# A change to a kernel

A Trainium2 kernel in raw Bass. Each change is traced through the code before it is run; then its result is given, and at the end why.

## The inputs

The reference program's inputs, by name, type and shape:

~~~text
x: float32 [8, 128, 512]
itok_B_9_3973: int32 [8]
condB_codebook: float32 [8]
L0_cond_conv_w: float32 [1, 1, 5]
L0_ffn_w_gate: float32 [1376, 512]
L0_ffn_w_up: float32 [1376, 512]
L0_ffn_w_down: float32 [512, 1376]
L1_cond_weight: float32 [512, 512]
L1_cond_scale_log: float32 [512, 4, 1]
L1_cond_lora_A: float32 [64, 512]
L1_cond_lora_B: float32 [512, 64]
L1_ffn_W_base: float32 [512, 512]
L1_ffn_b_base: float32 [512]
L1_ffn_lora_A: float32 [16, 8, 512]
L1_ffn_lora_B: float32 [16, 512, 8]
L1_ffn_router_W: float32 [16, 512]
L1_ffn_router_b: float32 [16]
L1_ffn_domain_prior: float32 [16]
L1_ffn_active: int32 [4]
~~~

## The kernel

This version passes the check below. Parts that the changes do not touch are left out, as marked.

~~~python
from contextlib import ExitStack
import concourse.bass as bass
from concourse import mybir
F32 = mybir.dt.float32
F32R = mybir.dt.float32r
BF16 = mybir.dt.bfloat16
I16 = mybir.dt.int16
I32 = mybir.dt.int32
ALU = mybir.AluOpType
ACT = mybir.ActivationFunctionType
AX = mybir.AxisListType
P = 128
NB, E, H = 8, 128, 512
F = 1376
KH = H // P
KF = -(-F // P)
FL = F - (KF - 1) * P
CHUNKS = [(0, 464), (464, 464), (928, 448)]
NC = len(CHUNKS)
NCB = 8
NT = NCB - 1
GROUP = 128
RANK0 = 64
LORA0_FACTOR = 32.0 / RANK0
NE, NACT, RK = 16, 4, 8
ZC = NACT * RK
ZL = ZC + NACT
MC = H + ZL
ZS = 3 * ZC + 2
TAPS = 5
SMALL = NCB + TAPS + NB + NACT
NW = float(F * H)
QMAX = 127.0
EPS = 1e-5
ROUND = 1.5 * 2 ** 23
WARM_UP = 3
ROW_BLOCKS = (0, 2, 1, 3)
DOWN_PARTS = [(0, 3, P), (3, 3, P), (6, 2, P), (8, 2, P), (KF - 1, 1, FL)]
def build(nc, x, small, w_gate_t, w_up_t, w_down_t, cond_w, scale_log, lora0, w_base_t, b_base,
          lora1, router, out):
    with ExitStack() as ctx:
        def sb(name, shape, dt=F32):
            return ctx.enter_context(nc.sbuf_tensor(name, shape, dt))
        def sem(name):
            return ctx.enter_context(nc.semaphore(name))
        bank = [ctx.enter_context(nc.psum_tensor(f"bank{i}", [P, 512], F32)) for i in range(8)]
        bank_hT = [bank[0][:].bitcast(BF16), bank[1][:].bitcast(BF16)]
        bank_down = bank[2]
        bank_xT = bank[3][:].bitcast(BF16)
        bank_zt = [bank[3], bank[1]]
        bank_zr = bank[0]
        bank_zs = [bank[3], bank[1]]
        bank_m = [bank[7], bank[6], bank[0], bank[1]]
        bank_ms = bank[2]
        bank_delta = bank[0:4]
        bank_cb = bank[4:8]
        bank_sel = bank[0]
        bank_b = bank[1]
        bank_conv = bank[3][:, 0:NB]
        bank_total = [bank[3][:, NB:NB + KH], bank[5][:, 0:KH], bank[1][:, 0:len(DOWN_PARTS)]]
        bank_warm = bank[7]
        bank_g = [bank[4], bank[6]]
        bank_u = [bank[5], bank[7]]
        bank_y = [bank[i] for i in (4, 5, 6, 7, 2, 0, 4, 5)]
        xs = sb("xs", [P, NB, H])
        raw = [sb("raw_gate_down", [P, KF * H]), sb("raw_up", [P, KH * F])]
        raw_gate = raw[0][:, 0:KH * F].rearrange("p (k f) -> p k f", k=KH)
        raw_up = raw[1][:, :].rearrange("p (k f) -> p k f", k=KH)
        raw_down = raw[0][:, :].rearrange("p (j h) -> p j h", j=KF)
        cond = sb("cond", [P, KH, H])
        wbt = sb("wbt", [P, KH, H])
# ... lines 72 to 136 left out
        s_u = sb("s_u", [P, NB])
        wsum = sb("wsum", [P, 3, len(DOWN_PARTS)])
        wtot = sb("wtot", [P, 3])
        wscale = sb("wscale", [P, 3])
# ... lines 141 to 143 left out
        tern_u = sb("tern_u", [P, KH, F], BF16)
        tern_d = sb("tern_d", [P, KF, H], BF16)
        junk_a = tern_d[:].rearrange("p j h -> p (j h)")[:, 0:4 * H]
        tern_i = sb("tern_i", [P, 2, KH * CHUNKS[0][1]], I16)
        xq_i = lora_sb[:, 0, :].bitcast(I16).rearrange("p (i h) -> p i h", i=2)
# ... lines 149 to 154 left out
        h_b = raw[1][:, 3 * F:4 * F].bitcast(BF16).rearrange("p (i f) -> p i f", i=2)
        hmax = sb("hmax", [P, 2, NC])
        hred = sb("hred", [P, NB])
        harow = sb("harow", [P, NB])
        hrec = sb("hrec", [P, NB])
        hq = sb("hq", [P, NB])
        s_d = sb("s_d", [P, NB])
        h_t = delta[:].rearrange("p k h -> p (k h)")[:, 0:KF * P].bitcast(BF16)\
            .rearrange("p (i j e) -> p i j e", i=2, j=KF)
        ms_t = delta[0:ZL, 0, :]
        m_h = sb("m_h", [P, KH, MC], F32R)
# ... lines 166 to 184 left out
        ld_up = [sem(f"ld_up{k}") for k in range(KH)]
        ld_down = [sem(f"ld_down{i}") for i in range(len(DOWN_PARTS))]
        stored = sem("stored")
        iota_done = sem("iota_done")
# ... lines 189 to 215 left out
        cl_done = sem("cl_done")
        qx_done = sem("qx_done")
        xf_done = sem("xf_done")
        band_done = sem("band_done")
# ... lines 220 to 243 left out
        hb_done = sem("hb_done")
        ht_ps = sem("ht_ps")
        ht_done = sem("ht_done")
        down_ps = sem("down_ps")
        x1_done = sem("x1_done")
        x1t_ps = sem("x1t_ps")
# ... lines 250 to 255 left out
        ex_done = sem("ex_done")
        zs_done = sem("zs_done")
        zt_ps = sem("zt_ps")
        zt_done = sem("zt_done")
# ... lines 260 to 262 left out
        def chunk_no(b, c):
            return NC * b + c
        block = ctx.enter_context(nc.Block())
        @block.sync
        def _(sp):
# ... lines 268 to 280 left out
            for k in range(KH):
                sp.dma_start(raw_up[:, k, :], up_v[:, k, :]).then_inc(ld_up[k], 16)
            sp.wait_ge(tern_out, NC)
            for i, (j0, n, rows) in enumerate(DOWN_PARTS):
                src = w_down_t[j0 * P:j0 * P + (n - 1) * P + rows, :].rearrange("(j p) h -> p j h", p=rows)
                sp.dma_start(raw_down[0:rows, j0:j0 + n, :], src).then_inc(ld_down[i], 16)
            for b in range(NB):
                sp.wait_ge(res_done, b + 1)
# ... lines 289 to 291 left out
        def _(pool):
# ... lines 293 to 310 left out
                v = cond[:, k, :].rearrange("p (g i) -> p g i", g=KH)
                pool.tensor_tensor(v, v, scl_inv[:, k, :].unsqueeze(2).broadcast_to([P, KH, GROUP]),
                                   ALU.mult).then_inc(norm_done, 1)
            pool.wait_ge(ch_done, 1)
            pool.tensor_tensor(m_l[:, :, 0:H], wbt[:], m_h[:, :, 0:H].bitcast(F32), ALU.subtract)\
                .then_inc(cl_done, 1)
            pool.wait_ge(delta_done, KH)
            for k in range(0, KH, 2):
                pool.wait_ge(value_done, k + 1)
                pool.tensor_tensor(cond[:, k, :], cond[:, k, :], delta[:, k, :], ALU.add).then_inc(weff_even, 1)
            pool.wait_ge(ld_small, 16)
            pool.tensor_scalar(band[:], diff[:], -2.0, cw[:, 0:1], ALU.is_equal, ALU.mult).then_inc(band_step, 1)
            for i in range(1, TAPS):
                pool.tensor_scalar(band_t[:], diff[:], float(i - 2), cw[:, i:i + 1], ALU.is_equal,
                                   ALU.mult).then_inc(band_step, 1)
                pool.wait_ge(band_step, 2 * i)
                pool.tensor_tensor(band[:], band[:], band_t[:], ALU.add)\
                    .then_inc(band_step if i < TAPS - 1 else band_done, 1)
                if i < TAPS - 1:
                    pool.wait_ge(band_step, 2 * i + 1)
            pool.wait_ge(qx_done, 2)
            pool.wait_ge(xq_done, 2)
            for b in range(2, NB):
                if b >= 3:
                    pool.wait_ge(xq_done, b)
                pool.tensor_scalar(junk[:], xs[:, b, :], gate[:, b:b + 1], qx[:, b:b + 1],
                                   ALU.mult, ALU.mult).then_inc(xf_done, 1)
                pool.wait_ge(xf_done, b - 1)
                pool.wait_ge(xt_ps, b - 1)
                pool.tensor_scalar(xq_b[:, b % 2, :], junk[:], ROUND, ROUND, ALU.add,
                                   ALU.subtract).then_inc(xq_done, 1)
        @block.scalar
        def _(act):
            act.dma_start(small_sb[:], small.partition_broadcast(P)).then_inc(ld_small, 16)
            act.dma_start(lora_sb[0:RANK0, :, :], lora0).then_inc(ld_lora, 16)
            act.dma_start(slog[:], scale_log).then_inc(ld_slog, 16)
            act.wait_ge(iota_done, 3)
            act.activation(table_use[:], part[:], ACT.Exp, scale=0.0)
            act.wait_ge(ld_lora, 16)
            act.activation(lora_a, lora_a, ACT.Copy, scale=LORA0_FACTOR).then_inc(lora_scaled, 1)
            def diagonals(i):
                act.activation(diag_h[:, i, :], ident[:], ACT.Copy,
                               scale=step_h[:, i:i + 1].bitcast(F32)).then_inc(diag_done, 1)
                act.activation(diag_l[:, i, :], ident[:], ACT.Copy, scale=step_l[:, i:i + 1]).then_inc(diag_done, 1)
            act.wait_ge(ident_done, 2)
            act.wait_ge(step_done, 1)
# ... lines 357 to 360 left out
            for k in range(KH):
                act.wait_ge(norm_step, k + 1)
                act.activation(delta[:, k, :], bank_delta[k][:], ACT.Copy).then_inc(delta_done, 1)
            for i in range(2, NT):
                diagonals(i)
            act.wait_ge(ld_wbase, 16)
            act.activation(m_h[:, :, 0:H], wbt[:], ACT.Copy).then_inc(ch_done, 1)
            def weight_sum(i, k, src, rows=P):
                n = src.shape[1] * (src.shape[2] if len(src.shape) > 2 else 1)
                dst = junk_a[0:rows, 0:n]
                if k > 0:
                    act.wait_ge(wsum_done[i], k)
                elif i > 0:
                    act.wait_ge(wsum_done[i - 1], KH)
                if len(src.shape) > 2:
                    dst = dst.rearrange("p (j h) -> p j h", j=src.shape[1])
                act.activation(dst, src, ACT.Abs, accum_out=wsum[0:rows, i, k:k + 1]).then_inc(wsum_done[i], 1)
            act.wait_ge(eps_done, 1)
            for k in range(KH):
                act.wait_ge(ld_gate[k], 16)
                weight_sum(0, k, raw_gate[:, k, :])
            def weight_sum_up(k):
                act.wait_ge(ld_up[k], 16)
                weight_sum(1, k, raw_up[:, k, :])
            def rounded_chunk(i, c):
                n = i * NC + c
                f0, w = CHUNKS[c]
                act.wait_ge(winv_done, i + 1)
                if n >= 2:
                    act.wait_ge(tern_out, n - 1)
                src = (raw_gate, raw_up)[i]
                act.activation(tern_i[:, n % 2, 0:KH * w].rearrange("p (k f) -> p k f", k=KH),
                               src[:, :, f0:f0 + w], ACT.Copy, scale=winv[:, i:i + 1]).then_inc(tern_int, 1)
            weight_sum_up(0)
            for n, k in enumerate(ROW_BLOCKS):
                act.wait_ge(*((weff_even, k // 2 + 1) if k % 2 == 0 else (weff_odd, k // 2 + 1)))
                act.activation(w_h[:, k, :], cond[:, k, :], ACT.Copy).then_inc(wh_done, 1)
            for k in range(1, KH):
                weight_sum_up(k)
            rounded_chunk(0, 1)
            act.wait_ge(b_ps, 1)
            act.wait_ge(rows_done, 5)
            act.activation(b_full[:], bank_b[0:ZS, :], ACT.Copy, scale=two_row[0:ZS, :]).then_inc(b_full_done, 1)
            rounded_chunk(1, 0)
            act.wait_ge(conv_ps, 1)
# ... lines 406 to 410 left out
            for k in range(KH):
                act.activation(m_h[:, k, 0:H], bank_m[k][:], ACT.Copy).then_inc(mh_done, 1)
            act.wait_ge(mst_ps, 1)
            act.activation(ms_t, bank_ms[0:ZL, :], ACT.Copy).then_inc(mst_done, 1)
            def weight_sum_down(i):
                j0, n, rows = DOWN_PARTS[i]
                act.wait_ge(ld_down[i], 16)
                weight_sum(2, i, raw_down[0:rows, j0:j0 + n, :], rows)
            def rounded_down(i):
                j0, n, rows = DOWN_PARTS[i]
                act.wait_ge(winv_done, 3)
                act.wait_ge(tern_out, 2 * NC + max(i - 1, 0))
                act.activation(tern_i[0:rows, 0, 0:n * H].rearrange("p (k f) -> p k f", k=n),
                               raw_down[0:rows, j0:j0 + n, :], ACT.Copy,
                               scale=winv[0:rows, 2:3]).then_inc(tern_int, 1)
            def x_evacuate(b):
                act.wait_ge(xt_ps, b + 1)
                if b >= 2:
                    act.wait_ge(gu_ps, NC * (b - 1))
                act.activation(xq_t[:, b % 2, :, :], bank_xT[:, 0:H].rearrange("p (k e) -> p k e", k=KH),
                               ACT.Copy).then_inc(xt_done, 1)
            def silu_chunk(b, c):
                n = chunk_no(b, c)
                w = CHUNKS[c][1]
                act.wait_ge(gu_ps, n + 1)
                if n >= 2:
                    act.wait_ge(hmul_done, n - 1)
                act.activation(silu[:, n % 2, 0:w], bank_g[n % 2][:, 0:w], ACT.Silu,
                               scale=s_g[:, b:b + 1]).then_inc(silu_done, 1)
            def hidden_round(b):
                act.wait_ge(hscale_done, b + 1)
                if b >= 2:
                    act.wait_ge(hb_done, b - 1)
                act.activation(h_i[:, b % 2, :], hbuf[b % 2], ACT.Copy,
                               scale=hq[:, b:b + 1]).then_inc(hint_done, 1)
            def hidden_evacuate(b):
                for half, (j0, j1) in enumerate(((0, 6), (6, KF - 1))):
                    act.wait_ge(ht_ps, 2 * b + half + 1)
                    if b >= 2 and half == 0:
                        act.wait_ge(down_ps, b - 1)
                    src = bank_hT[half]
                    if half == 1:
                        act.activation(h_t[0:FL, b % 2, KF - 1, :], src[0:FL, (j1 - j0) * P:(j1 - j0 + 1) * P],
                                       ACT.Copy).then_inc(ht_done, 1)
                    act.activation(h_t[:, b % 2, j0:j1, :],
                                   src[:, 0:(j1 - j0) * P].rearrange("p (j e) -> p j e", e=P),
                                   ACT.Copy).then_inc(ht_done, 1)
            def x1_high(b):
                act.wait_ge(x1t_ps, b + 1)
                act.activation(x1t_h[:, b, :, :], bank_down[:].rearrange("p (k e) -> p k e", k=KH),
                               ACT.Copy).then_inc(x1h_done, 1)
            weight_sum_down(0)
            x_evacuate(0)
            weight_sum_down(1)
            for b in range(NB + 2):
                if b < NB:
                    silu_chunk(b, 0)
                if b >= 2:
                    x1_high(b - 2)
                if b == 0:
                    weight_sum_down(2)
                    act.wait_ge(folds_ps, 1)
                    act.activation(m_h[:, :, H:MC], bank_ms[:, 0:KH * ZL].rearrange("p (k c) -> p k c", k=KH),
                                   ACT.Copy).then_inc(mh_done, 1)
                if b == 1:
                    rounded_down(0)
                    rounded_down(2)
                    rounded_down(4)
                if b < NB:
                    silu_chunk(b, 1)
                if 1 <= b <= NB:
                    hidden_evacuate(b - 1)
                if b + 1 < NB:
                    x_evacuate(b + 1)
                if b == 0:
                    weight_sum_down(3)
                if b < NB:
                    silu_chunk(b, 2)
                if b == 0:
                    weight_sum_down(4)
                if b < NB:
                    hidden_round(b)
            for half in range(2):
                act.wait_ge(zlt_ps, half + 1)
                act.activation(zlt[:, 4 * half * P:4 * (half + 1) * P], bank_zt[half][0:ZL, :],
                               ACT.Copy).then_inc(zlt_done, 1)
            act.wait_ge(lmax_done, 1)
            act.activation(ex[:], lg[:], ACT.Exp).then_inc(ex_done, 1)
            for i in range(2):
                act.wait_ge(zt_ps, i + 1)
                act.activation(zt[:, 4 * i:4 * i + 4, :], bank_zs[i][0:ZS, :].rearrange("p (b e) -> p b e", b=4),
                               ACT.Copy).then_inc(zt_done, 1)
        @block.tensor
        def _(pe):
            def keep_clock(n):
                for i in range(n):
                    pe.matmul(bank_warm[:], ident[:], t_iota[:], start=True, stop=True)
            pe.wait_ge(ident_done, 2)
            pe.wait_ge(iota_done, 6)
            keep_clock(WARM_UP)
            pe.wait_ge(lora_scaled, 1)
            for k in range(KH):
                pe.matmul(bank_delta[k][:], lora_bt[:, k * P:(k + 1) * P], lora_a,
                          start=True, stop=True).then_inc(delta_ps, 1)
            keep_clock(WARM_UP)
            def weight_total(i, dst, parts):
                pe.wait_ge(wsum_done[i], parts)
                pe.matmul(dst, ones[:], wsum[:, i, 0:parts], start=True, stop=True).then_inc(wtot_ps, 1)
            def selection(k):
# ... lines 520 to 522 left out
                if k < KH:
                    pe.matmul(bank_sel[:, k * ZL:k * ZL + ZC], l1a[:, k * P:(k + 1) * P], sel_er[:, 0:ZC],
                              start=True, stop=True)
                    pe.matmul(bank_sel[:, k * ZL + ZC:(k + 1) * ZL], rw[:, k * P:(k + 1) * P], sel_e[:],
                              start=True, stop=True)
                else:
                    for i in range(2):
                        mm = pe.matmul(bank_sel[:, KH * ZL + i * NACT:KH * ZL + (i + 1) * NACT], pr_bc[:, i, :],
# ... lines 531 to 550 left out
            def conv():
                pe.wait_ge(band_done, 1)
                pe.wait_ge(ymean_done, 1)
                pe.wait_ge(wtot_read, 1)
                pe.matmul(bank_conv, band[:], ymean[:], start=True, stop=True).then_inc(conv_ps, 1)
            def x_transposes(b):
                pe.wait_ge(xq_done, b + 1)
                pe.wait_ge(ident_done, 2)
                if b == 0:
                    pe.wait_ge(yexp_done, 1)
                else:
                    pe.wait_ge(xt_done, b)
                for k in range(KH):
                    mm = pe.transpose(bank_xT[:, k * P:(k + 1) * P], xq_b[:, b % 2, k * P:(k + 1) * P],
                                      ident_b[:])
                mm.then_inc(xt_ps, 1)
            weight_total(0, bank_total[0], KH)
            pe.wait_ge(value_done, KH)
            pe.wait_ge(ch_done, 1)
            pe.wait_ge(cl_done, 1)
            def fold(k):
                n = 0
                for w, c, parts in ((w_h, m_h, wh_done), (w_h, m_l, wh_done), (w_l, m_h, wl_done)):
                    for i, o in enumerate(ROW_BLOCKS):
                        if k == 0:
                            pe.wait_ge(parts, i + 1)
                        mm = pe.matmul(bank_m[k][:], w[:, o, k * P:(k + 1) * P], c[:, o, 0:H],
                                       start=(n == 0), stop=(n == 3 * KH - 1))
                        n += 1
                mm.then_inc(fold_ps, 1)
            for k in range(KH):
# ... lines 582 to 586 left out
                if k == 1:
                    conv()
                    weight_total(1, bank_total[1], KH)
            n = 0
            for c, w in ((m_h, w_h), (m_l, w_h), (m_h, w_l)):
# ... lines 592 to 596 left out
            def fold_last_columns():
                pe.wait_ge(mst_done, 1)
                for k in range(KH):
                    mm = pe.transpose(bank_ms[:, k * ZL:(k + 1) * ZL], ms_t[:, k * P:(k + 1) * P],
                                      ident[0:ZL, 0:ZL])
                mm.then_inc(folds_ps, 1)
            x_transposes(0)
            def gate_up(b, c):
                n = chunk_no(b, c)
                f0, w = CHUNKS[c]
                if c == 0:
                    pe.wait_ge(xt_done, b + 1)
                if b == 0:
                    pe.wait_ge(tern_out, NC + c + 1)
                if n == 0:
                    pe.wait_ge(wtot_read, 2)
                if n == 1:
                    pe.wait_ge(ml_done, 2)
                if n >= 2:
                    pe.wait_ge(silu_done, n - 1)
                    pe.wait_ge(hmul_done, n - 1)
                for dst, w_t in ((bank_g[n % 2], tern_g), (bank_u[n % 2], tern_u)):
                    for k in range(KH):
                        mm = pe.matmul(dst[:, 0:w], xq_t[:, b % 2, k, :], w_t[:, k, f0:f0 + w],
                                       start=(k == 0), stop=(k == KH - 1))
                mm.then_inc(gu_ps, 1)
            def hidden_transposes(b):
                pe.wait_ge(hb_done, b + 1)
                for half, (j0, j1) in enumerate(((0, 6), (6, KF))):
                    if b == 0:
                        pe.wait_ge(ml_done, KH)
                        pe.wait_ge(wtot_read, 3)
                    else:
                        pe.wait_ge(ht_done, 3 * (b - 1) + 1 + 2 * half)
                    for j in range(j0, j1):
                        rows = P if j < KF - 1 else FL
                        mm = pe.transpose(bank_hT[half][0:rows, (j - j0) * P:(j - j0 + 1) * P],
                                          h_b[:, b % 2, j * P:j * P + rows], ident_b[:])
                    mm.then_inc(ht_ps, 1)
            def down(b):
                if b == 0:
                    pe.wait_ge(tern_out, 2 * NC + len(DOWN_PARTS))
                    pe.wait_ge(ml_done, KH + 1)
                else:
                    pe.wait_ge(x1l_done, b)
                pe.wait_ge(ht_done, 3 * (b + 1))
                for j in range(KF):
                    rows = P if j < KF - 1 else FL
                    mm = pe.matmul(bank_down[:], h_t[0:rows, b % 2, j, :], tern_d[0:rows, j, :],
                                   start=(j == 0), stop=(j == KF - 1))
                mm.then_inc(down_ps, 1)
            def x1_transposes(b):
                pe.wait_ge(x1_done, b + 1)
                for k in range(KH):
                    mm = pe.transpose(bank_down[:, k * P:(k + 1) * P], xs[:, b, k * P:(k + 1) * P], ident[:])
                mm.then_inc(x1t_ps, 1)
            def z_logits(half):
                b0 = 4 * half
                pe.wait_ge(x1l_done, b0 + 4)
                if half == 0:
                    pe.wait_ge(xt_done, NB)
                else:
                    pe.wait_ge(ht_done, 3 * NB)
                n = 0
                for k in range(KH):
                    for m, a in ((m_h, x1t_h), (m_h, x1t_l), (m_l, x1t_h)):
                        mm = pe.matmul(bank_zt[half][0:ZL, :], m[:, k, H:MC], a[:, b0:b0 + 4, k, :],
                                       start=(n == 0), stop=(n == 3 * KH - 1))
                        n += 1
                mm.then_inc(zlt_ps, 1)
            def z_rows():
                pe.wait_ge(zlt_done, 2)
                for b in range(NB):
                    mm = pe.transpose(bank_zr[:, b * ZL:(b + 1) * ZL], zlt[:, b * P:(b + 1) * P],
                                      ident[0:ZL, 0:ZL])
                mm.then_inc(zl_ps, 1)
            def layer1(b):
                if b < 4:
                    n = chunk_no(NB - 1, NC - 1) - (1 if b // 2 != (NC * NB - 1) % 2 else 0)
                    pe.wait_ge(silu_done, n + 1)
                    pe.wait_ge(hmul_done, n + 1)
                elif b == 4:
                    pe.wait_ge(x1l_done, NB)
                elif b == 5:
                    pe.wait_ge(zs_done, 1)
                else:
                    pe.wait_ge(res_done, b - 5)
                pe.wait_ge(x1l_done, b + 1)
                n = 0
                for k in range(KH):
                    for a, m in ((x1t_h, m_h), (x1t_h, m_l), (x1t_l, m_h)):
                        pe.matmul(bank_y[b][:], a[:, b, k, :], m[:, k, 0:H], start=(n == 0), stop=False)
                        n += 1
            def experts(b):
                pe.wait_ge(zt_done, b // 4 + 1)
                pe.wait_ge(b_done, 1)
                pe.matmul(bank_y[b][:], zt[:, b, :], b_stack[:], start=False, stop=True).then_inc(y_ps, 1)
            for b in range(NB):
                gate_up(b, 0)
                if b == 0:
                    fold_last_columns()
                if b == 1:
                    pe.wait_ge(ml_done, KH)
                    weight_total(2, bank_total[2], len(DOWN_PARTS))
                if b >= 2:
                    x1_transposes(b - 2)
                gate_up(b, 1)
                if b >= 1:
                    hidden_transposes(b - 1)
                if b + 1 < NB:
                    x_transposes(b + 1)
                gate_up(b, 2)
                if b >= 1:
                    down(b - 1)
            last = NB - 1
            layer1(0)
            x1_transposes(last - 1)
            hidden_transposes(last)
            layer1(1)
            down(last)
            layer1(2)
            x1_transposes(last)
            z_logits(0)
            z_logits(1)
            layer1(3)
            z_rows()
            layer1(4)
            pe.wait_ge(zs_done, 1)
            for b in range(NB):
                mm = pe.transpose(bank_zs[b // 4][0:ZS, (b % 4) * P:(b % 4 + 1) * P], zstack[:, b, :], ident[:])
                if b % 4 == 3:
                    mm.then_inc(zt_ps, 1)
            for b in range(NB):
                if b >= 5:
                    layer1(b)
                experts(b)
        @block.vector
        def _(dve):
            links = [0]
            def link(ins):
                links[0] += 1
                ins.then_inc(dve_chain, 1)
                dve.wait_ge(dve_chain, links[0])
            dve.memset(wsum[:], 0.0).then_inc(eps_done, 1)
            link(dve.memset(eps12[:], 1e-12))
            dve.wait_ge(iota_done, 1)
            dve.tensor_scalar(ident[:], diff[:], 0.0, None, ALU.is_equal).then_inc(ident_done, 1)
            dve.tensor_scalar(ident_b[:], diff[:], 0.0, None, ALU.is_equal).then_inc(ident_done, 1)
            dve.wait_ge(ld_small, 16)
            link(dve.tensor_reduce(cbm[:, 0:1], cb, AX.X, ALU.max, apply_absolute_value=True))
            link(dve.tensor_scalar(cbm[:, 1:2], cbm[:, 0:1], 1e-8, None, ALU.max))
            link(dve.reciprocal(cbm[:, 2:3], cbm[:, 1:2]))
            link(dve.tensor_scalar(cbn[:], cb, cbm[:, 2:3], None, ALU.mult))
            link(dve.tensor_tensor(th[:], cbn[:, 0:NT], cbn[:, 1:NCB], ALU.add))
            dve.tensor_tensor(step[:], cbn[:, 1:NCB], cbn[:, 0:NT], ALU.subtract)
            link(dve.tensor_scalar(th[:], th[:], 0.5, None, ALU.mult))
            def t(i):
                return th[:, i:i + 1]
# ... lines 755 to 791 left out
            def x_sum(b):
                dve.wait_ge(ld_x[b], 16)
                link(dve.scalar_tensor_tensor(junk[:], t_iota[:], len_f[:, b:b + 1], xs[:, b, :], ALU.is_lt,
                                              ALU.mult, accum_out=ysum[:, b:b + 1]))
            for i in range(NT):
# ... lines 797 to 799 left out
                if i == 3:
                    x_sum(0)
                    x_sum(1)
            def weight_scale(i, src):
                dve.wait_ge(wtot_ps, i + 1)
                dve.tensor_reduce(wtot[:, i:i + 1], src, AX.X, ALU.add).then_inc(wtot_read, 1)
                dve.wait_ge(wtot_read, i + 1)
                link(dve.tensor_scalar(wscale[:, i:i + 1], wtot[:, i:i + 1], 1.0 / NW, EPS, ALU.mult, ALU.max))
                dve.tensor_scalar(w127[:, i:i + 1], wscale[:, i:i + 1], 1.0 / QMAX, None, ALU.mult)
                dve.reciprocal(winv[:, i:i + 1], wscale[:, i:i + 1]).then_inc(winv_done, 1)
                dve.wait_ge(winv_done, i + 1)
            def ternary(i, dst, src, n_before, rows=P, rounded_by_act=0):
                n = src.shape[1] * src.shape[2]
                tmp = tern_i[0:rows, n_before % 2, 0:n].rearrange("p (k f) -> p k f", k=src.shape[1])
                if rounded_by_act:
                    dve.wait_ge(tern_int, rounded_by_act)
                else:
                    if n_before >= 1:
                        dve.wait_ge(tern_out, n_before)
                    link(dve.tensor_scalar(tmp, src, winv[0:rows, i:i + 1], None, ALU.mult))
                dve.tensor_scalar(dst, tmp, 1.0, -1.0, ALU.min, ALU.max).then_inc(tern_out, 1)
            def ternary_chunk(i, c, rounded_by_act=0):
                f0, w = CHUNKS[c]
                ternary(i, (tern_g, tern_u)[i][:, :, f0:f0 + w], (raw_gate, raw_up)[i][:, :, f0:f0 + w],
                        i * NC + c, rounded_by_act=rounded_by_act)
            for b in range(2, 6):
                x_sum(b)
# ... lines 827 to 834 left out
            for k in range(1, KH, 2):
                dve.tensor_tensor(cond[:, k, :], cond[:, k, :], delta[:, k, :], ALU.add).then_inc(weff_odd, 1)
            for i, k in enumerate(ROW_BLOCKS):
                dve.wait_ge(wh_done, i + 1)
                dve.tensor_tensor(w_l[:, k, :], cond[:, k, :], w_h[:, k, :].bitcast(F32),
                                  ALU.subtract).then_inc(wl_done, 1)
            weight_scale(0, bank_total[0])
            ternary_chunk(0, 0)
            dve.wait_ge(sel_ps, 1)
# ... lines 844 to 847 left out
            dve.tensor_copy(lg[:, 0:2, :], bank_sel[:, KH * ZL:KH * ZL + 2 * NACT]
                            .rearrange("p (i a) -> p i a", i=2)).then_inc(sel_read, 1)
            x_sum(6)
            x_sum(7)
            dve.tensor_tensor(ymean[:], ysum[:], len_r[:], ALU.mult).then_inc(ymean_done, 1)
            ternary_chunk(0, 1, rounded_by_act=1)
            weight_scale(1, bank_total[1])
            ternary_chunk(0, 2)
            ternary_chunk(1, 0, rounded_by_act=2)
            ternary_chunk(1, 1)
            ternary_chunk(1, 2, rounded_by_act=3)
            def x_scales(b0, b1):
                o = slice(b0, b1)
                link(dve.tensor_reduce(rmax[:, o], xs[:, o, :], AX.X, ALU.max, apply_absolute_value=True))
                link(dve.tensor_tensor(arow[:, o], rmax[:, o], gate[:, o], ALU.mult))
                link(dve.tensor_scalar(arow[:, o], arow[:, o], EPS, None, ALU.max))
                link(dve.reciprocal(qx[:, o], arow[:, o]))
                dve.tensor_scalar(s_g[:, o], arow[:, o], w127[:, 0:1], None, ALU.mult)
                dve.tensor_scalar(s_u[:, o], arow[:, o], w127[:, 1:2], None, ALU.mult)
                dve.tensor_scalar(qx[:, o], qx[:, o], QMAX, None, ALU.mult).then_inc(qx_done, 1)
                dve.wait_ge(qx_done, 1 if b0 == 0 else 2)
            dve.wait_ge(yexp_done, 1)
            link(dve.tensor_scalar(yexp[:], yexp[:], 1.0, None, ALU.add))
            link(dve.reciprocal(gate[:], yexp[:]))
            x_scales(0, 2)
            def x_quantise(b):
                link(dve.tensor_scalar(xq_i[:, b % 2, :], xs[:, b, :], gate[:, b:b + 1], qx[:, b:b + 1],
                                       ALU.mult, ALU.mult))
                dve.tensor_copy(xq_b[:, b % 2, :], xq_i[:, b % 2, :]).then_inc(xq_done, 1)
            x_quantise(0)
            x_quantise(1)
            def stacked_b():
                dve.wait_ge(b_full_done, 1)
                dve.wait_ge(rows_done, 5)
                link(dve.tensor_copy(b_high, b_full[:]))
                link(dve.tensor_scalar(b_full[:], b_full[:], low_row[0:ZS, :], None, ALU.mult))
                dve.scalar_tensor_tensor(b_stack[:], b_high.bitcast(F32), sign_row[0:ZS, :], b_full[:],
                                         ALU.mult, ALU.add).then_inc(b_done, 1)
                dve.wait_ge(lp_done, 1)
                link(dve.tensor_tensor(log_prior[:], log_prior[:], lg[:, 1, :], ALU.add))
            def m_low(k):
                dve.wait_ge(mh_done, k + 1)
                if k < KH:
                    dst, src, high = m_l[:, k, 0:H], bank_m[k][:], m_h[:, k, 0:H]
                else:
                    src = bank_ms[:, 0:KH * ZL].rearrange("p (k c) -> p k c", k=KH)
                    dst, high = m_l[:, :, H:MC], m_h[:, :, H:MC]
                dve.tensor_tensor(dst, src, high.bitcast(F32), ALU.subtract).then_inc(ml_done, 1)
            m_low(0)
            m_low(1)
            def ternary_down():
                weight_scale(2, bank_total[2])
                for i, (j0, n, rows) in enumerate(DOWN_PARTS):
                    ternary(2, tern_d[0:rows, j0:j0 + n, :], raw_down[0:rows, j0:j0 + n, :], 2 * NC + i,
                            rows, rounded_by_act=4 + i // 2 if i % 2 == 0 else 0)
            def hidden_chunk(b, c):
                n = chunk_no(b, c)
                f0, w = CHUNKS[c]
                dve.wait_ge(silu_done, n + 1)
                if c == 0 and b >= 2:
                    dve.wait_ge(hint_done, b - 1)
                if n == 0:
                    dve.wait_ge(tern_out, 2 * NC)
                hs = hbuf[b % 2][:, f0:f0 + w]
                dve.tensor_tensor(hs, bank_u[n % 2][:, 0:w], silu[:, n % 2, 0:w], ALU.mult)\
                    .then_inc(hmul_done, 1)
                dve.wait_ge(hmul_done, n + 1)
                link(dve.tensor_reduce(hmax[:, b % 2, c:c + 1], hs, AX.X, ALU.max, apply_absolute_value=True))
            def hidden_scale(b):
                o = slice(b, b + 1)
                link(dve.tensor_reduce(hred[:, o], hmax[:, b % 2, :], AX.X, ALU.max))
                link(dve.tensor_scalar(harow[:, o], hred[:, o], s_u[:, o], EPS, ALU.mult, ALU.max))
                link(dve.reciprocal(hrec[:, o], harow[:, o]))
                dve.tensor_scalar(hq[:, o], hrec[:, o], QMAX, s_u[:, o], ALU.mult, ALU.mult)\
                    .then_inc(hscale_done, 1)
            def hidden_bf16(b):
                dve.wait_ge(hint_done, b + 1)
                if b >= 2:
                    dve.wait_ge(ht_ps, 2 * (b - 1))
                dve.tensor_copy(h_b[:, b % 2, :], h_i[:, b % 2, :]).then_inc(hb_done, 1)
            def residual(b):
                o = slice(b, b + 1)
                link(dve.tensor_scalar(s_d[:, o], harow[:, o], w127[:, 2:3], None, ALU.mult))
                dve.wait_ge(down_ps, b + 1)
                dve.scalar_tensor_tensor(xs[:, b, :], bank_down[:], s_d[:, o], xs[:, b, :],
                                         ALU.mult, ALU.add).then_inc(x1_done, 1)
            def x1_low(b):
                dve.wait_ge(x1h_done, b + 1)
                dve.tensor_tensor(x1t_l[:, b, :, :], bank_down[:].rearrange("p (k e) -> p k e", k=KH),
                                  x1t_h[:, b, :, :].bitcast(F32), ALU.subtract).then_inc(x1l_done, 1)
            for b in range(NB + 2):
                if 1 <= b <= NB:
                    hidden_bf16(b - 1)
                if b < NB:
                    hidden_chunk(b, 0)
                if b == 0:
                    m_low(2)
                    m_low(3)
                if b == 1:
                    ternary_down()
                    m_low(KH)
                if b == 4:
                    stacked_b()
                if b >= 2:
                    x1_low(b - 2)
                if b < NB:
                    hidden_chunk(b, 1)
                if b == 0:
                    x_scales(2, NB)
                if b < NB:
                    hidden_chunk(b, 2)
                    hidden_scale(b)
                if 1 <= b <= NB:
                    residual(b - 1)
            dve.wait_ge(zl_ps, 1)
            link(dve.tensor_copy(zl[:], bank_zr[:, 0:NB * ZL].rearrange("p (b c) -> p b c", b=NB)))
            link(dve.tensor_tensor(lg[:], zl[:, :, ZC:ZL], log_prior[:].unsqueeze(1).broadcast_to([P, NB, NACT]),
                                   ALU.add))
            link(dve.tensor_reduce(lmax[:], lg[:], AX.X, ALU.max))
            dve.tensor_tensor(lg[:], lg[:], lmax[:].unsqueeze(2).broadcast_to([P, NB, NACT]),
                              ALU.subtract).then_inc(lmax_done, 1)
            dve.wait_ge(ex_done, 1)
            link(dve.tensor_reduce(esum[:], ex[:], AX.X, ALU.add))
            link(dve.reciprocal(esum[:], esum[:]))
            link(dve.tensor_tensor(alpha[:], ex[:], esum[:].unsqueeze(2).broadcast_to([P, NB, NACT]), ALU.mult))
            for a in range(NACT):
                ins = dve.tensor_tensor(zz[:, :, a * RK:(a + 1) * RK], zl[:, :, a * RK:(a + 1) * RK],
                                        alpha[:, :, a:a + 1].broadcast_to([P, NB, RK]), ALU.mult)
            link(ins)
            link(dve.tensor_copy(zz_h[:], zz[:]))
            dve.memset(zstack[:, :, 3 * ZC:ZS], 1.0)
            high = zz_h[:].bitcast(F32)
            dve.tensor_copy(zstack[:, :, 0:ZC], high)
            dve.tensor_copy(zstack[:, :, 2 * ZC:3 * ZC], high)
            dve.tensor_tensor(zstack[:, :, ZC:2 * ZC], zz[:], high, ALU.subtract).then_inc(zs_done, 1)
            for b in range(NB):
                dve.wait_ge(y_ps, b + 1)
                dve.tensor_tensor(xs[:, b, :], bank_y[b][:], xs[:, b, :], ALU.add).then_inc(res_done, 1)
def kernel(x, itok_B_9_3973, condB_codebook, L0_cond_conv_w, L0_ffn_w_gate, L0_ffn_w_up, L0_ffn_w_down,
# ... lines 987 to 1011 left out
    for name, a in layout.items():
        a = np.ascontiguousarray(a)
        arrays[f"in_{name}"] = a
        args[name] = nc.dram_tensor(f"in_{name}", a.shape, mybir.dt.from_np(a.dtype), kind="ExternalInput").ap()
    args["out"] = nc.dram_tensor("out_x", (NB, E, H), F32, kind="ExternalOutput").ap()
# ... lines 1017 to 1020 left out
~~~

## The check

Each version is built for the chip and then run in the instruction-level simulator with its race detector on. The run must end, and the outputs must be finite and agree with the reference within bounds. A version can fail by a data race, a semaphore race, a deadlock, NaN or inf, wrong values, a read of memory that it has not written, or a refusal by the build. The simulator fills memory that was never written with NaN and refuses most reads of bytes that still belong to an earlier tile. The race detector takes semaphore waits and drains, with what follows from them, as order. Queue order serves between TensorE's matmuls and transposes, except in the row-tile case below; on another engine it does not order a compute instruction's write after an earlier compute instruction's read, whatever the distance. It also counts as data races, when nothing orders them, two engines on one PSUM bank and 32-partition quadrant, reads included; two matmuls from different row tiles of one tiling mode into one bank and quadrant; and two Pool instructions in which different Q7 cores both read or both write the same 16 partitions, the cores being counted from each operand's start partition. A wait on an engine's compute instruction covers its earlier compute instructions. Most reads of SBUF or PSUM bytes last written under another tensor's name are refused, padding included.

## Change 1, to the kernel above

~~~diff
--- before.py
+++ after.py
@@ -48,7 +48,7 @@
         bank_down = bank[2]
         bank_xT = bank[3][:].bitcast(BF16)
         bank_zt = [bank[3], bank[1]]
-        bank_zr = bank[0]
+        bank_zr = bank[3]
         bank_zs = [bank[3], bank[1]]
         bank_m = [bank[7], bank[6], bank[0], bank[1]]
         bank_ms = bank[2]
@@ -328,9 +328,9 @@
                     .then_inc(band_step if i < TAPS - 1 else band_done, 1)
                 if i < TAPS - 1:
                     pool.wait_ge(band_step, 2 * i + 1)
-            pool.wait_ge(qx_done, 2)
             pool.wait_ge(xq_done, 2)
             for b in range(2, NB):
+                pool.wait_ge(qx_done, 2 if b < 4 else 3)
                 if b >= 3:
                     pool.wait_ge(xq_done, b)
                 pool.tensor_scalar(junk[:], xs[:, b, :], gate[:, b:b + 1], qx[:, b:b + 1],
@@ -443,18 +443,18 @@
                     act.wait_ge(hb_done, b - 1)
                 act.activation(h_i[:, b % 2, :], hbuf[b % 2], ACT.Copy,
                                scale=hq[:, b:b + 1]).then_inc(hint_done, 1)
-            def hidden_evacuate(b):
-                for half, (j0, j1) in enumerate(((0, 6), (6, KF - 1))):
-                    act.wait_ge(ht_ps, 2 * b + half + 1)
-                    if b >= 2 and half == 0:
-                        act.wait_ge(down_ps, b - 1)
-                    src = bank_hT[half]
-                    if half == 1:
-                        act.activation(h_t[0:FL, b % 2, KF - 1, :], src[0:FL, (j1 - j0) * P:(j1 - j0 + 1) * P],
-                                       ACT.Copy).then_inc(ht_done, 1)
-                    act.activation(h_t[:, b % 2, j0:j1, :],
-                                   src[:, 0:(j1 - j0) * P].rearrange("p (j e) -> p j e", e=P),
+            def hidden_evacuate(b, half):
+                j0, j1 = ((0, 6), (6, KF - 1))[half]
+                act.wait_ge(ht_ps, 2 * b + half + 1)
+                if b >= 2 and half == 0:
+                    act.wait_ge(down_ps, b - 1)
+                src = bank_hT[half]
+                if half == 1:
+                    act.activation(h_t[0:FL, b % 2, KF - 1, :], src[0:FL, (j1 - j0) * P:(j1 - j0 + 1) * P],
                                    ACT.Copy).then_inc(ht_done, 1)
+                act.activation(h_t[:, b % 2, j0:j1, :],
+                               src[:, 0:(j1 - j0) * P].rearrange("p (j e) -> p j e", e=P),
+                               ACT.Copy).then_inc(ht_done, 1)
             def x1_high(b):
                 act.wait_ge(x1t_ps, b + 1)
                 act.activation(x1t_h[:, b, :, :], bank_down[:].rearrange("p (k e) -> p k e", k=KH),
@@ -465,8 +465,6 @@
             for b in range(NB + 2):
                 if b < NB:
                     silu_chunk(b, 0)
-                if b >= 2:
-                    x1_high(b - 2)
                 if b == 0:
                     weight_sum_down(2)
                     act.wait_ge(folds_ps, 1)
@@ -474,22 +472,28 @@
                                    ACT.Copy).then_inc(mh_done, 1)
                 if b == 1:
                     rounded_down(0)
-                    rounded_down(2)
-                    rounded_down(4)
                 if b < NB:
                     silu_chunk(b, 1)
                 if 1 <= b <= NB:
-                    hidden_evacuate(b - 1)
+                    hidden_evacuate(b - 1, 0)
+                if b >= 2:
+                    x1_high(b - 2)
                 if b + 1 < NB:
                     x_evacuate(b + 1)
                 if b == 0:
                     weight_sum_down(3)
+                if b == 1:
+                    rounded_down(2)
                 if b < NB:
                     silu_chunk(b, 2)
+                if 1 <= b <= NB:
+                    hidden_evacuate(b - 1, 1)
                 if b == 0:
                     weight_sum_down(4)
                 if b < NB:
                     hidden_round(b)
+                if b == 1:
+                    rounded_down(4)
             for half in range(2):
                 act.wait_ge(zlt_ps, half + 1)
                 act.activation(zlt[:, 4 * half * P:4 * (half + 1) * P], bank_zt[half][0:ZL, :],
@@ -678,7 +682,7 @@
                 elif b == 4:
                     pe.wait_ge(x1l_done, NB)
                 elif b == 5:
-                    pe.wait_ge(zs_done, 1)
+                    pe.wait_ge(ht_done, 3 * NB)
                 else:
                     pe.wait_ge(res_done, b - 5)
                 pe.wait_ge(x1l_done, b + 1)
@@ -699,35 +703,37 @@
                     pe.wait_ge(ml_done, KH)
                     weight_total(2, bank_total[2], len(DOWN_PARTS))
                 if b >= 2:
-                    x1_transposes(b - 2)
+                    down(b - 2)
                 gate_up(b, 1)
                 if b >= 1:
                     hidden_transposes(b - 1)
                 if b + 1 < NB:
                     x_transposes(b + 1)
+                if b >= 2:
+                    x1_transposes(b - 2)
                 gate_up(b, 2)
-                if b >= 1:
-                    down(b - 1)
             last = NB - 1
             layer1(0)
+            down(last - 1)
+            layer1(1)
+            hidden_transposes(last)
             x1_transposes(last - 1)
-            hidden_transposes(last)
-            layer1(1)
+            layer1(2)
             down(last)
-            layer1(2)
+            layer1(3)
             x1_transposes(last)
             z_logits(0)
             z_logits(1)
-            layer1(3)
+            layer1(4)
             z_rows()
-            layer1(4)
+            layer1(5)
             pe.wait_ge(zs_done, 1)
             for b in range(NB):
                 mm = pe.transpose(bank_zs[b // 4][0:ZS, (b % 4) * P:(b % 4 + 1) * P], zstack[:, b, :], ident[:])
                 if b % 4 == 3:
                     mm.then_inc(zt_ps, 1)
             for b in range(NB):
-                if b >= 5:
+                if b >= 6:
                     layer1(b)
                 experts(b)
         @block.vector
@@ -865,7 +871,7 @@
                 dve.tensor_scalar(s_g[:, o], arow[:, o], w127[:, 0:1], None, ALU.mult)
                 dve.tensor_scalar(s_u[:, o], arow[:, o], w127[:, 1:2], None, ALU.mult)
                 dve.tensor_scalar(qx[:, o], qx[:, o], QMAX, None, ALU.mult).then_inc(qx_done, 1)
-                dve.wait_ge(qx_done, 1 if b0 == 0 else 2)
+                dve.wait_ge(qx_done, 1 + b0 // 2)
             dve.wait_ge(yexp_done, 1)
             link(dve.tensor_scalar(yexp[:], yexp[:], 1.0, None, ALU.add))
             link(dve.reciprocal(gate[:], yexp[:]))
@@ -895,11 +901,10 @@
                 dve.tensor_tensor(dst, src, high.bitcast(F32), ALU.subtract).then_inc(ml_done, 1)
             m_low(0)
             m_low(1)
-            def ternary_down():
-                weight_scale(2, bank_total[2])
-                for i, (j0, n, rows) in enumerate(DOWN_PARTS):
-                    ternary(2, tern_d[0:rows, j0:j0 + n, :], raw_down[0:rows, j0:j0 + n, :], 2 * NC + i,
-                            rows, rounded_by_act=4 + i // 2 if i % 2 == 0 else 0)
+            def ternary_down(i):
+                j0, n, rows = DOWN_PARTS[i]
+                ternary(2, tern_d[0:rows, j0:j0 + n, :], raw_down[0:rows, j0:j0 + n, :], 2 * NC + i,
+                        rows, rounded_by_act=4 + i // 2 if i % 2 == 0 else 0)
             def hidden_chunk(b, c):
                 n = chunk_no(b, c)
                 f0, w = CHUNKS[c]
@@ -944,21 +949,29 @@
                     m_low(2)
                     m_low(3)
                 if b == 1:
-                    ternary_down()
+                    weight_scale(2, bank_total[2])
+                if b >= 2:
+                    residual(b - 2)
+                if b < NB:
+                    hidden_chunk(b, 1)
+                if b == 1:
+                    ternary_down(0)
+                    ternary_down(1)
+                if b == 2:
+                    x_scales(4, NB)
                     m_low(KH)
                 if b == 4:
                     stacked_b()
                 if b >= 2:
                     x1_low(b - 2)
                 if b < NB:
-                    hidden_chunk(b, 1)
-                if b == 0:
-                    x_scales(2, NB)
-                if b < NB:
                     hidden_chunk(b, 2)
                     hidden_scale(b)
-                if 1 <= b <= NB:
-                    residual(b - 1)
+                if b == 0:
+                    x_scales(2, 4)
+                if b == 1:
+                    for i in range(2, len(DOWN_PARTS)):
+                        ternary_down(i)
             dve.wait_ge(zl_ps, 1)
             link(dve.tensor_copy(zl[:], bank_zr[:, 0:NB * ZL].rearrange("p (b c) -> p b c", b=NB)))
             link(dve.tensor_tensor(lg[:], zl[:, :, ZC:ZL], log_prior[:].unsqueeze(1).broadcast_to([P, NB, NACT]),
~~~

### Trace

1. The hunks, in order.
 - `bank_zr` moves from `bank[0]` to `bank[3]`.
 - Pool waits `qx_done` at 2 for b < 4, else 3.
 - ACT: `hidden_evacuate` is split by half.
 - ACT loop: `x1_high` and `rounded_down(2)`, `(4)` move later; half 1 follows `silu_chunk(b, 2)`.
 - PE: `layer1(5)` waits `ht_done` 24 instead of `zs_done`.
 - PE loop: `down(b - 2)` replaces `down(b - 1)`, `x1_transposes` moves, and the tail is reordered.
 - DVE: the `x_scales` wait becomes `1 + b0 // 2`.
 - DVE: `ternary_down` takes one part.
 - DVE loop: `residual(b - 2)` moves before chunk 1; `m_low(KH)` moves to b == 2; `x_scales` is split into (2,4) and (4,8).

2. Does `qx_done` still count correctly? `x_scales(0,2)`, `(2,4)` and `(4,8)` give 1, 2, 3, and `1 + b0 // 2` gives 1, 2, 3. Pool rows 2 and 3 need columns 2:4 (value 2), and rows 4 to 7 need 4:8 (value 3). Call (2,4) closes DVE's trip 0, and call (4,8) sits in trip 2. The counts agree with the reads.

3. Does the split of the down ternaries hold together? `rounded_down(0)`, `(2)` and `(4)` wait `tern_out` at 6, 7 and 9 and raise `tern_int` to 4, 5 and 6. DVE trip 1 runs `weight_scale(2)`, `hidden_chunk(1, 1)`, then parts 0 and 1, bringing `tern_out` to 7 and 8. Part 2 brings it to 9, part 3 to 10 and part 4 to 11.
 - ACT writes slot 0 for part 2 only after `tern_out` 7, when part 0 has been read. It writes slot 0 for part 4 only after 9, when part 2 has been read.
 - Slot 1 for part 3 is written after `tern_out` 9, past part 1's read.
 - ACT's `rounded_down(2)` precedes `silu_chunk(1, 2)`, and DVE's parts 0 and 1 precede `hidden_chunk(1, 2)`, so no cycle arises. `rounded_down(4)` follows `hidden_round(1)`, whose `hscale_done` comes before part 2 on DVE.

4. Is trip 1 free of a stall elsewhere? `weight_total(2)` waits `ml_done` 4, from `m_low(0..3)`, the last two in DVE trip 0. It also waits `wsum_done[2]` at 5, reached in ACT trip 0. `hidden_transposes(0)` waits `wtot_read` 3, from `weight_scale(2)`, which DVE runs after chunk (1,0). `gate_up(1, 2)`, n = 5, waits `silu_done` and `hmul_done` at 4, both from chunk 3. `x_transposes(2)` waits `xq_done` 3, from Pool's row 2, enabled by `qx_done` 2. `hidden_evacuate(0, 0)` raises `ht_done` to 1, and half 1 raises it to 2 and 3. Trip 1 completes.

5. Trip 2 on PE. `gate_up(2, 0)`, n = 6, waits `xt_done` 3, and `silu_done` and `hmul_done` at 5; all arrive. Next comes `down(0)`, which for b == 0 runs `pe.wait_ge(tern_out, 2 * NC + len(DOWN_PARTS))`, that is 11, reached at the end of DVE trip 1. Then comes `pe.wait_ge(ml_done, KH + 1)`, that is 5.

6. Who raises `ml_done` to 5? The printed increments are in `m_low`: `dve.tensor_tensor(dst, src, high.bitcast(F32), ALU.subtract).then_inc(ml_done, 1)`. Calls 0 to 3 make 4, which matches `gate_up`'s wait for 2 at n == 1 and `hidden_transposes`' wait for `KH`. The fifth is `m_low(KH)`, reading `bank_ms`, which is `bank[2]`, the same bank as `bank_down`. The wait thus protects that read from `down(0)`'s overwrite.

7. Where does DVE issue `m_low(KH)` now? Trip 2 runs, in order:
 - `hidden_bf16(1)`: needs `hint_done` 2, which ACT gave in trip 1.
 - `hidden_chunk(2, 0)`: needs `silu_done` 7 and `hint_done` 1; both arrive.
 - `residual(0)`: after its link it runs `dve.wait_ge(down_ps, b + 1)`, that is `down_ps` ≥ 1.
 - `hidden_chunk(2, 1)`.
 - `x_scales(4, NB)`, then `m_low(KH)`.
 
 The only `down_ps` increment is `mm.then_inc(down_ps, 1)` at the end of `down`, and the first call is `down(0)`.

8. Can anything break that loop? PE stands in `down(0)` with `ml_done` at 4, wanting 5. DVE stands in `residual(0)` with `down_ps` at 0, wanting 1. The fifth `ml_done` lies behind DVE's wait on one in-order queue, and the first `down_ps` lies behind PE's wait on its own queue. In the old order `m_low(KH)` ran in DVE trip 1, directly after the down ternaries and before `residual(0)`. The new placement puts it behind `residual(0)`. Left-out vector lines all precede the loop; an extra `ml_done` there would also disturb the waits for 2 and 4, and nothing printed suggests one. ACT then stops at `silu_chunk(2, 1)` for want of `gu_ps` 8. Pool stops at row 4 for want of `qx_done` 3, also behind DVE.

9. Does a race come first? Up to the stall, bank 2 is written by the fold transposes and read by ACT's copy after `folds_ps` 1; `down(0)` never issues. Banks 0 and 1 take `hidden_transposes(0)` after `ml_done` 4 and `wtot_read` 3, so `m_low(2)`, `m_low(3)` and the total's read are done. `hidden_transposes(1)` lies behind the stalled `down(0)`. No earlier unordered pair appears.

10. Remaining places, briefly. `bank_zr` on `bank[3]`: `z_rows` waits `zlt_done` 2, so ACT has read `bank_zt[0]` on that bank; the later `bank_zs[0]` writes wait `zs_done`, past DVE's copy of `bank_zr`. `layer1(5)` into `bank[0]` waits `ht_done` 24, past the last read of `bank_hT[0]`. These close, but the run does not get that far.

11. Weighing. The cycle between `down(0)` and `residual(0)` depends on no timing and is met on every schedule, at the third trip. No other fault was found ahead of it. The forecast is that the run never ends: PE waits for `ml_done` 5 while DVE waits for `down_ps` 1.

Verdict before the run: it deadlocks (chance of passing: 2 in 100).

### Result

The version deadlocked.

~~~text
DeadlockException: Deadlock detected!
simulate(): machine quiescent with 15 timeline(s) still parked — deadlock:
  Core 0: DVE waits for PE, PE waits for DVE.
  Core 0: DVE is stuck at I-1717 (TensorScalarPtr, kernel.py:937): down_ps (Sem192) is 0 and must be >= 1. PE I-803 (Matmult, kernel.py:649) would add 1, but comes 11 instructions after I-792, where PE is stuck; 7 more instructions would add to it.
  Core 0: PE is stuck at I-792 (
~~~

## Trying a fix

Steps 5 to 8 already found this. The message's DVE wait, down_ps 0 against 1, is `residual(0)`; PE's stop at I-792 is cut, but fits `down(0)` wanting `ml_done` 5. A repair must issue `m_low(KH)` ahead of `residual(0)`; directly before it, in trip 2, keeps the rest of the new order.

~~~diff
--- before.py
+++ after.py
@@ -951,4 +951,6 @@
                 if b == 1:
                     weight_scale(2, bank_total[2])
+                if b == 2:
+                    m_low(KH)
                 if b >= 2:
                     residual(b - 2)
@@ -960,5 +962,4 @@
                 if b == 2:
                     x_scales(4, NB)
-                    m_low(KH)
                 if b == 4:
                     stacked_b()
~~~

`m_low(KH)` needs only `mh_done` 5 from ACT's trip 0, and `hidden_chunk(2, 0)` before it needs only `gate_up(2, 0)`, which PE issues ahead of `down(0)`. So `ml_done` reaches 5 and the cycle opens. Counts and space are unchanged. The risk is a hidden fault in later trips or the reordered tail; bank 2's handoffs, the `ht_done` counts and the `bank_zr` move close on the printed lines, while aliases in left-out lines remain open. Chance of passing: 88 in 100.

The patched version passed the check.

The pass confirms that the cycle is gone and shows no second fault; the patched version was not run on a chip. The patch cures the fault and keeps the change but for the late `m_low(KH)`, now ahead of `residual(0)`. In the forecast, "needs only `gate_up(2, 0)`" is false: `hidden_chunk(2, 0)` waits for `silu_done` 7 and `hint_done` 1; neither needs `down(0)`, so the conclusion stands. The end of DVE's trip 1 would also serve.

## Why change 1 failed

The rule comes from the code: an engine's queue cannot pass its own unmet wait. The kernel before the change ran `m_low(KH)` in trip 1, ahead of `residual(0)`, so the last increment that `down(0)` needs never lay behind a wait on `down(0)` itself. A chip would hang too, not run: the Trainium skill's page on debugging hangs lists unsatisfiable semaphore waits as a cause.

The trace in hindsight. The forecast was right. Steps 5 to 8 decided it, with step 7 placing `m_low(KH)` behind `residual(0)`. The message confirms the PE and DVE cycle. The patched version's pass fits the closures in steps 2, 3, 4 and 10, because it keeps those changes. Step 8 touched on left-out vector lines for further `ml_done` increments; the deadlock agrees that none supplied the fifth.

To carry over. When work is reordered on engines that wait for each other, find for each wait the call whose increment brings the semaphore to the awaited value. Check that this call does not now sit behind a wait that can be met, directly or through other engines, only by work that the waiting engine issues later in its own queue.
